# A change to a kernel

A Trainium2 kernel in raw Bass. Each change is traced through the code before it is run; then its result is given, and at the end why.

## The inputs

From the reference program:

~~~python
kernel_name = 'mk_gnn_resnorm_d4_gnn_r8_887f20'
~~~

The reference program's inputs, by name, type and shape:

~~~text
x: float32 [1250, 1024]
src: int32 [21250]
dst: int32 [21250]
L0_gnn_qmask: float32 [50, 60, 2]
L0_gnn_W1: float32 [1024, 512]
L0_gnn_b1: float32 [512]
L0_gnn_gate_w: float32 [4, 1024, 1]
L0_gnn_gate_b: float32 [4, 1]
L1_gnn_W_self0: float32 [1024, 1024]
L1_gnn_W_neigh0: float32 [1024, 1024]
L1_gnn_b0: float32 [1024]
L1_gnn_W_self1: float32 [1024, 1024]
L1_gnn_W_neigh1: float32 [1024, 1024]
L1_gnn_b1: float32 [1024]
L2_gnn_W: float32 [1024, 1024]
L2_gnn_a: float32 [1, 2048]
L3_gnn_W: float32 [1024, 1024]
L3_gnn_b: float32 [1024]
~~~

## The kernel

This version passes the check below. Parts that the changes do not touch are left out, as marked.

~~~python
import numpy as np
import concourse.bass as bass
from concourse import mybir
from contextlib import ExitStack
from dataclasses import dataclass
from itertools import accumulate
N, D, E = 1250, 1024, 21250
T = 125
NT = N // T
# ... lines 10 to 28 stand in the diff
X0_AT = [2 * k for k in range(8)]
X_FROM = 16
X_UNITS = 64
X_AT = [X_FROM + u * (NC - X_FROM) // X_UNITS for u in range(X_UNITS)]
X_END = [X_AT[8 * n + 7] for n in range(8)]
@dataclass
# ... lines 35 to 41 left out
class Waiter:
    def __init__(self, eng):
        self.eng, self.seen = eng, {}
    def wait_ge(self, sem, v):
        if v > self.seen.get(id(sem), 0):
            self.eng.wait_ge(sem, v)
            self.seen[id(sem)] = v
# ... lines 49 to 71 left out
def numbered(*kinds):
    at = [j for j, job in enumerate(JOBS) if job.kind in kinds]
    return at, {j: i for i, j in enumerate(at)}
# ... lines 75 to 80 left out
for _j, _job in enumerate(JOBS):
    if _job.w >= 0:
        LAST_X[_job.w] = _j
FIRST_X = {h: next(j for j, job in enumerate(JOBS) if job.w == h) for h in LAST_X}
# ... lines 85 to 97 left out
FI = {j: i for i, j in enumerate(FJ)}
PJ = [j for j, job in enumerate(JOBS) if job.kind in ("gate", "att", "kept", "loop") or job.second]
PI = {j: i for i, j in enumerate(PJ)}
J0 = {k: next(j for j, job in enumerate(JOBS) if job.kind == "gate" and job.layer == k) for k in range(4)}
# ... lines 102 to 174 left out
def banks():
    idle, had, held, bank, before = list(range(6)), [None] * 6, {}, {}, {}
    for j, job in enumerate(JOBS):
        if job.kind == "x1":
            b = 4 + j % 2
            bank[j], before[j], had[b] = b, had[b], j
            continue
        b = idle.pop(0)
        bank[j], before[j] = b, had[b]
        had[b] = j
        if job.kind in ("mean", "self"):
# ... lines 186 to 188 left out
            else:
                idle += [bank[other], b] if JOBS[other].kind == "mean" else [b, bank[other]]
                had[bank[other]] = had[b] = j
        else:
            idle.append(b)
    return bank, before
# ... lines 195 to 197 left out
for _j, _job in enumerate(JOBS):
    if _job.second:
        PARTNER[_j] = next(i for i, o in enumerate(JOBS) if o.kind in ("mean", "self") and o.kind != _job.kind
                           and (o.d, o.half, o.layer) == (_job.d, _job.half, _job.layer))
W2_AT = {}
for _j, _job in enumerate(JOBS):
    if _job.layer == 1 and _job.half == 0 and (_job.kind == "self" or (_job.kind == "z" and _job.d > 3)):
        W2_AT[_j] = len(W2_AT)
def r_uses():
    of, by, n = {}, {}, 0
    for j, job in enumerate(JOBS):
# ... lines 209 to 220 left out
def tail_groups():
    of, all_ = {}, [6 + i % 2 for i in range(3 * NT + 1)]
    amid = {}
    for j, job in enumerate(JOBS):
# ... lines 225 to 253 left out
    TAIL_AT.setdefault(tail_turn(_j), []).append(_j)
AMID_AT = {tail_turn(j) + 1: j for j in AMID}
TAIL_FIRST = {j for j in FJ if finishes(j) == 1 or finishes(j) == 0 and j + 3 < LAST_GATE}
def same_bank_before(i):
    return next((k for k in range(i - 1, -1, -1) if GROUP_BANK[k] == GROUP_BANK[i]), None)
# ... lines 259 to 265 stand in the diff
    AXX = mybir.AxisListType.X
    FMAX = 3.0e38
    def dram(name, shape, dt):
        return nc.dram_tensor(name, shape, dt, kind="Internal").ap()
    a_d = dram("a_d", (NT, 128, NT * T), i16)
    at_d = dram("at_d", (NT, 128, NT * T), i16)
    x_d = [dram(f"x_d{i}", (NT, 128, D), f32) for i in range(3)]
    xT_d = [xT] + [dram(f"xT_d{i}", (NT, 128, 8 * T), f32) for i in range(1, 4)]
# ... lines 274 to 277 left out
    WHALF = [W1]
    for wn, wsf in ((Wn0, Ws0), (Wn1, Ws1)):
        for f in range(2):
            WHALF += [wn[:, f * HW:(f + 1) * HW], wsf[:, f * HW:(f + 1) * HW]]
    for w in (W2, W3):
# ... lines 283 to 285 left out
    with ctx:
        def sb(name, shape, dt, c=None):
            return (c or ctx).enter_context(nc.sbuf_tensor(name, shape, dt))
        def sem(name):
            return ctx.enter_context(nc.semaphore(name))
        te, ve, ac, po, sy = nc.tensor, nc.vector, nc.scalar, nc.gpsimd, nc.sync
# ... lines 292 to 299 left out
        ones = sb("ones", [128, 4], f32)
        half = sb("half", [128, 2 * NT], f32)
# ... lines 302 to 306 left out
        sm = sb("sm", [128, 16], f32)
# ... lines 308 to 316 left out
        bank = [ctx.enter_context(nc.psum_tensor(f"bank{i}", [128, HW], f32)) for i in range(8)]
# ... lines 318 to 321 left out
        GW = sb("GW", [128, 2, D], f32)
# ... lines 323 to 326 left out
        Ml = [sb("Ml0", [T, NT, T], fr)]
        TF = [sb(f"Tt{i}", [128, NT * T], f32) for i in range(2)]
        Tt = [t[0:T, :].rearrange("p (a c) -> p a c", c=T) for t in TF]
        ArF = [sb(f"Ar{i}", [128, NT, T], i16) for i in range(2)]
        Ar = [t[0:T, :, :] for t in ArF]
# ... lines 332 to 341 stand in the diff
        oL = [sb(f"oL{i}", [T, BATCH, T + 1], bf, ca) for i in range(2)]
        zz = sb("zz", [128, HW], bf, ca)
        Af = [sb(f"Af{i}", [T, NT, T], f32, ca) for i in range(2)]
        AF16 = [sb(f"A16{i}", [128, NT, T], i16, ca) for i in range(2)]
        AT16 = [sb(f"AT16{i}", [128, NT, T], i16, ca) for i in range(2)]
        A16 = [t[0:T, :, :] for t in AF16]
        ca.close()
# ... lines 349 to 361 left out
        STG = [ws[0][:], ws[1][:]] + [TF[i // 2][:, (i % 2) * HW:(i % 2) * HW + HW] for i in range(4)] + [u[:] for u in UF] + \
            [GW[:, 1, f * HW:(f + 1) * HW] for f in range(2)] + [XB[:, f * HW:(f + 1) * HW] for f in range(2)]
        d_edge, d_gb, d_b = sem("d_edge"), sem("d_gb"), sem("d_b")
        d_stage = [sem(f"d_stage{i}") for i in range(12)]
        d_xs = [sem(f"d_xs{i}") for i in range(2)]
        d_ar = [sem(f"d_ar{i}") for i in range(2)]
        d_t = [sem(f"d_t{i}") for i in range(2)]
        d_m = [sem(f"d_m{i}") for i in range(3)]
        d_r = [sem(f"d_r{i}") for i in range(4)]
        d_gw = [sem(f"d_gw{i}") for i in range(2)]
        d_yl = [sem(f"d_yl{i}") for i in range(2)]
        d_ul = [sem(f"d_ul{i}") for i in range(2)]
        d_a = [sem(f"d_a{i}") for i in range(2)]
        d_at = [sem(f"d_at{i}") for i in range(2)]
        d_xt = [sem(f"d_xt{i}") for i in range(2)]
        d_xo = [sem(f"d_xo{i}") for i in range(2)]
        d_ol = [sem(f"d_ol{i}") for i in range(2)]
        d_or = [sem(f"d_or{i}") for i in range(2)]
        s_pad, s_p, s_zz = sem("s_pad"), sem("s_p"), sem("s_zz")
        s_pool0, s_flag, s_a16, s_ok, s_ol, s_ch, s_ev = (sem(n) for n in (
            "s_pool0", "s_flag", "s_a16", "s_ok", "s_ol", "s_ch", "s_ev"))
        s_deg, s_rstd = sem("s_deg"), sem("s_rstd")
        s_xh, s_xl, s_wh, s_wl = (sem(n) for n in ("s_xh", "s_xl", "s_wh", "s_wl"))
        s_tanh, s_sum, s_leak, s_exp, s_mul = (sem(n) for n in ("s_tanh", "s_sum", "s_leak", "s_exp", "s_mul"))
        s_mh, s_ml, s_half, s_diag = (sem(n) for n in ("s_mh", "s_ml", "s_half", "s_diag"))
        s_mm, s_ms, s_tt, s_te = (sem(n) for n in ("s_mm", "s_ms", "s_tt", "s_te"))
        s_zh, s_zl, s_g, s_post, s_pq = (sem(n) for n in ("s_zh", "s_zl", "s_g", "s_post", "s_pq"))
# ... lines 389 to 394 stand in the diff
        gS, gP = sem("gS"), sem("gP")
        own = {"v": 0, "a": 0, "p": 0}
        def chain(e, ins):
            own[e] += 1
            ins.then_inc(s_own[e], 1)
        def t_release(q, j):
# ... lines 401 to 403 left out
            if JOBS[j].kind == "att":
                q.wait_ge(s_half, JOBS[j].d + 1)
# ... lines 406 to 426 left out
        def build_over(q):
            q.wait_ge(s_ch, NC)
# ... lines 429 to 489 left out
        def sync_program(_):
            q = Waiter(sy)
            def stage(g):
                h, k = divmod(g, 8)
                stage_free(q, g)
                sy.dma_start(STG[staging(g)], WHALF[h][k * 128:(k + 1) * 128, :]).then_inc(d_stage[staging(g)], 16)
# ... lines 496 to 510 left out
            def load_r(i, src):
                r_release(q, i - 4)
                sy.dma_start(RF[i % 4][:], src).then_inc(d_r[i % 4], 16)
            def load(j):
                job = JOBS[j]
                if job.kind in ("x1", "z", "self"):
# ... lines 517 to 527 left out
                    sy.dma_start(xs[i % 2][:], src.rearrange("p (k n) -> p k n", k=8)).then_inc(d_xs[i % 2], 16)
                    return
                if job.kind == "mean" and job.d == 0:
                    f, l = job.half, job.layer - 1
                    prev = next((o for o in range(j - 1, -1, -1) if JOBS[o].second), None)
                    load_bias((b0, bb1)[l][f * HW:(f + 1) * HW], prev)
                if job.kind == "loop" and job.d == 0:
                    prev = next(o for o in range(j - 1, -1, -1) if o in PI)
                    load_bias(b3[job.half * HW:(job.half + 1) * HW], prev)
                if job.kind == "gate" and job.d == 5 and job.layer < 2:
                    load_gate(job.layer + 2)
                if job.kind == "kept":
                    t_release(q, T_BEFORE[j])
                    m_stored(q, ATT[job.d])
                    sy.dma_start(TF[t_slot(j)][:], m_d[job.d]).then_inc(d_t[t_slot(j)], 16)
# ... lines 543 to 558 left out
                sy.dma_start(ArF[i % 2][:], src).then_inc(d_ar[i % 2], 16)
            def store_left(d):
                q.wait_ge(s_pu, d + 1)
                q.wait_ge(d_ul[d % 2], 16 * (d // 2))
                sy.dma_start(ul_d[d], UF[d % 2][:]).then_inc(d_ul[d % 2], 16)
            def late(j):
                job = JOBS[j]
                if j == LAST_GATE + 2:
                    q.wait_ge(s_post, PI[J0[3]])
                    for i in range(2):
                        sy.dma_start(GW[:, i, :], a2[0:1, i * D:(i + 1) * D].partition_broadcast(128)
                                     .rearrange("p o c -> p (o c)")).then_inc(d_gw[i], 16)
                if j in W2_AT:
# ... lines 572 to 574 left out
                    sy.dma_start(RF[i % 4][:], W2[k * 128:(k + 1) * 128, h * HW:(h + 1) * HW]).then_inc(d_r[i % 4], 16)
                    return
                if j + 2 < NJ and JOBS[j + 2].kind == "att":
                    o = j + 2
                    q.wait_ge(s_mul, mul_done(o))
                    sy.dma_start(m_d[JOBS[o].d], T3[t_slot(o)]).then_inc(d_m[JOBS[o].d % 3], 16)
# ... lines 581 to 598 left out
            def result(j):
# ... lines 600 to 604 left out
                sy.dma_start(o[0:120, :], r[0:120, :]).then_inc(d_or[0], 16)
                sy.dma_start(o[120:T, :], r[120:T, :]).then_inc(d_or[1], 16)
            def store_x1(d):
                q.wait_ge(s_g, d + 1)
                q.wait_ge(d_yl[d % 2], 16 * (d // 2))
                sy.dma_start(yl_d[d], GF[:, d, :]).then_inc(d_yl[d % 2], 16)
            def store_counts(b):
                q.wait_ge(s_a16, b + 1)
                q.wait_ge(d_a[b % 2], 16 * (b // 2))
                sy.dma_start(a_d[b].rearrange("p (a c) -> p a c", c=T), AF16[b % 2][:]).then_inc(d_a[b % 2], 16)
                q.wait_ge(s_te, at_group(b, 2) + 1)
# ... lines 616 to 622 stand in the diff
            load(1)
            sy.dma_start(GB[:], gb.rearrange("k o -> o k").partition_broadcast(128).rearrange("p o k -> p (o k)")) \
                .then_inc(d_gb, 16)
            load_bias(b1, None)
            load_gate(0)
            load_gate(1)
# ... lines 629 to 654 left out
        def tensor_program(_):
            q = Waiter(te)
            big = {}
            def x_part(j, k, upper=True):
                job, i = JOBS[j], XI[j]
                o = bank[BANK[j]][0:T, :]
# ... lines 661 to 668 left out
                if upper:
                    te.matmul(o, xh[i % 2][:, k, :], wh[s][:], start=(k == 0), stop=False)
                te.matmul(o, xh[i % 2][:, k, :], wl[s][:], start=False, stop=False)
                m = te.matmul(o, xl[i % 2][:, k, :], wh[s][:], start=False, stop=(k == 7))
                if k == 7:
                    m.then_inc(s_mm, 1)
            def x0_upper(k):
                q.wait_ge(s_xh, 1)
                q.wait_ge(s_wh, k + 1)
                te.matmul(bank[BANK[0]][0:T, :], xh[0][:, k, :], wh[k][:], start=(k == 0), stop=False)
# ... lines 679 to 683 left out
            def attention_row(j):
# ... lines 685 to 691 left out
                te.transpose(bank[b][0:T, 0:T], PQ[0][1][:, d:d + 1].to_broadcast([T, T]), ident[0:T, 0:T]) \
                    .then_inc(s_tt, 1)
            def at_part(b, n):
# ... lines 695 to 699 left out
                for k in range(u, w):
                    m = te.transpose(bank[6 + i % 2][0:T, (k - u) * T:(k - u + 1) * T], Af[b % 2][:, k, :],
# ... lines 702 to 730 left out
            def build():
                q.wait_ge(s_pool0, 3)
                q.wait_ge(s_zz, 1)
                q.wait_ge(s_flag, 1)
                te.matmul(bank[7][0:1, 0:1], sm[0:T, 1:2], ones[0:T, 0:1], start=True, stop=True).then_inc(s_row, 1)
                q.wait_ge(s_flag, 2)
# ... lines 737 to 757 left out
                with nc.body("pe_general", valid_engines=[te.engine]):
                    te.sem_inc(gP, 1)
                    for t in range(NT):
                        for b in range(3 * t, 3 * t + 3):
                            zeroed(b, False)
                            w = NT * (BLOCK[b][1] - BLOCK[b][0])
                            with te.Fori(0, NC) as c:
                                te.wait_ge(gS, 2)
                                te.sem_clear(gS)
                                te.matmul(bank[b % 4][0:T, 0:w], oL[0][:, 0, 0:T], oK[0][:, 0:w], start=False,
# ... lines 768 to 776 left out
                    te.br("pe_counted")
# ... lines 778 to 785 left out
            def m_product(j):
                job, i = JOBS[j], MI[j] % 3
                o = bank[BANK[j]][0:T, :]
# ... lines 789 to 792 left out
                for n, s in enumerate(order):
# ... lines 794 to 798 left out
                    te.matmul(o, Mh[i][:, s, :], zh, start=(n == 0), stop=False)
                    if full:
                        te.matmul(o, Mh[i][:, s, :], zl, start=False, stop=False)
                        q.wait_ge(s_ml, part)
                        m = te.matmul(o, Ml[i][:, s, :], zh, start=False, stop=(n == NT - 1))
                    else:
                        if s == NT - 1:
                            q.wait_ge(s_ml, part)
                            with te.If(big["v"] > 0):
                                for r in range(NT):
                                    te.matmul(o, Ml[i][:, r, :], z_tile(z + r)[0], start=False, stop=False)
                        m = te.matmul(o, Mh[i][:, s, :], zl, start=False, stop=(s == NT - 1))
# ... lines 811 to 815 left out
            def last_product():
# ... lines 817 to 824 left out
                for n, (u, w) in enumerate(PARTS):
                    o = bank[LAST_BANKS[n]][0:T, u:w]
                    for s in range(NT):
                        zh, zl = z_tile(z + s)
                        te.matmul(o, Mh[i][:, s, :], zh[:, u:w], start=(s == 0), stop=False)
                        if s == NT - 1:
                            with te.If(big["v"] > 0):
                                for r in range(NT):
                                    te.matmul(o, Ml[i][:, r, :], z_tile(z + r)[0][:, u:w], start=False, stop=False)
                        m = te.matmul(o, Mh[i][:, s, :], zl[:, u:w], start=False, stop=(s == NT - 1))
                    m.then_inc(s_part, 1)
            def row_sums(j):
                d = JOBS[j].d
                q.wait_ge(s_half, d + 1)
# ... lines 839 to 848 stand in the diff
                n = 0
                for i, what, b in GROUPS[j]:
                    prev = same_bank_before(i)
                    if prev is not None:
                        q.wait_ge(s_te, prev + 1)
# ... lines 854 to 859 left out
                    if what == "row":
                        q.wait_ge(s_post, PI[j] + 1)
                        col = PQ[(job.layer + 1) % 2][0]
                        te.transpose(bank[b][0:T, 0:T], col[:, job.d:job.d + 1].to_broadcast([T, T]), ident[0:T, 0:T]) \
                            .then_inc(s_tt, 1)
                        continue
                    if what == "wc":
                        q.wait_ge(s_wc, 1)
                        a, g = divmod(job.d, 2)
                        for k in range(4):
                            m = te.transpose(bank[b][:, k * 128:(k + 1) * 128],
                                             WC[:, a, 4 * g + k:4 * g + k + 1].to_broadcast([128, 128]), ident[:, :])
# ... lines 872 to 879 left out
                    for k in range(4):
                        m = te.transpose(bank[b][:, k * T:(k + 1) * T], src[:, (4 * n + k) * 128:(4 * n + k + 1) * 128],
# ... lines 882 to 885 left out
            for j in range(NT - 1, NJ + 3):
# ... lines 887 to 900 left out
                if j == J0[0]:
                    q.wait_ge(s_flag, 3)
                    q.wait_ge(s_g, NT)
                    te.matmul(bank[5][0:1, 0:1], sm[0:T, 3:4], ones[0:T, 0:1], start=True, stop=True).then_inc(s_row, 1)
                if j == J0[0] + 4:
                    q.wait_ge(s_flag, 4)
                    big["v"] = te.value_load(flags[0:1, 1:2], min_val=0, max_val=T)
        def scalar_program(_):
# ... lines 909 to 948 left out
            def tanh(j, blocks):
# ... lines 950 to 953 left out
                q.wait_ge(s_pad, 6)
# ... lines 955 to 978 left out
            def exps(j):
                q.wait_ge(s_leak, JOBS[j].d + 1)
                ac.activation(Tt[t_slot(j)], Tt[t_slot(j)], ACT.Exp, scale=-1.0).then_inc(s_exp, 1)
            def z_upper(i, n, src, scale):
                if scale is None:
                    ac.copy(z_tile(i)[0], src).then_inc(s_zh, 1)
                else:
                    ac.activation(z_tile(i)[0], src, ACT.Copy, scale=scale[:, n:n + 1]).then_inc(s_zh, 1)
            def post(j):
# ... lines 988 to 1001 left out
                elif job.kind in ("att", "kept"):
# ... lines 1003 to 1006 left out
                    ac.activation(U[0], p, ACT.Relu, scale=RS[:, d:d + 1]).then_inc(s_elu, 1)
                    ac.activation(U[1], p, ACT.Exp, scale=RS[:, d:d + 1]).then_inc(s_elu, 1)
            def apply(j):
# ... lines 1010 to 1019 left out
                q.wait_ge(s_pad, 8)
# ... lines 1021 to 1032 left out
                ac.activation(X[:, HW:D], right, ACT.Identity, bias=m[:, 5:6], scale=m[:, 3:4]).then_inc(s_xo, 1)
# ... lines 1034 to 1047 left out
            def tail(j):
# ... lines 1049 to 1051 left out
                for i, what, b in GROUPS[j]:
                    q.wait_ge(s_tt, i + 1)
                    if what == "wc":
                        a, g = divmod(job.d, 2)
                        q.wait_ge(s_w2, 16)
                        ac.copy(GW[:, a, g * HW:(g + 1) * HW], bank[b][:]).then_inc(s_te, 1)
# ... lines 1058 to 1079 left out
            def attention_row(j):
# ... lines 1081 to 1084 left out
                ac.copy(PB[:, JOBS[AMID_AT[j]].d, :], bank[b][0:T, 0:T]).then_inc(s_te, 1)
# ... lines 1086 to 1105 left out
            def counts_whole(t):
# ... lines 1107 to 1109 left out
                q.wait_ge(s_pad, 2)
                ac.copy(A16[t % 2], Af[t % 2][:]).then_inc(s_a16, 1)
            def counts_turned(t):
                for n, (u, w) in enumerate(COLS3):
# ... lines 1114 to 1117 left out
                    q.wait_ge(s_pad, 4)
                    ac.activation(AT16[t % 2][0:T, u:w, :], bank[6 + i % 2][0:T, 0:(w - u) * T]
                                  .rearrange("p (a c) -> p a c", c=T), ACT.Copy, accum_out=DEG3[:, t, n:n + 1]).then_inc(s_te, 1)
            ac.dma_start(ei[:, 1, :], ed).then_inc(d_edge, 16)
# ... lines 1122 to 1128 left out
            for t in range(NT):
# ... lines 1130 to 1135 left out
                if t == 1:
                    q.wait_ge(s_pad, 4)
                    slab_split(q, 5)
                    for i in range(2):
                        ac.copy(TF[i][96:128, :], zz[96:128, 0:1].to_broadcast([32, NT * T])).then_inc(s_pad, 1)
# ... lines 1141 to 1197 left out
        def vector_program(_):
            q = Waiter(ve)
            big = {}
            def mine():
                q.wait_ge(s_own["v"], own["v"])
# ... lines 1203 to 1206 left out
            def second(j):
                job = JOBS[j]
                if job.kind in ("x1", "z", "self"):
# ... lines 1210 to 1215 left out
                    ve.tensor_tensor(xl[i % 2][:], xs[i % 2][:], xh[i % 2][:].bitcast(f32), ALU.subtract).then_inc(s_xl, 1)
# ... lines 1217 to 1219 left out
                if job.kind in ("mean", "loop"):
                    M = Ar[AI[j] % 2]
                    with ve.If(big["v"] > 0):
                        ve.tensor_tensor(Ml[i % 3][:], M[:], Mh[i % 3][:].bitcast(f32), ALU.subtract).then_inc(s_ml, 1)
                    with ve.Else():
                        ve.sem_inc(s_ml, 1)
                else:
                    M = Tt[t_slot(j)]
                    ve.tensor_tensor(Ml[i % 3][:], M[:], Mh[i % 3][:].bitcast(f32), ALU.subtract).then_inc(s_ml, 1)
            def second_part(j, part):
                i, blocks = MI[j], blocks_of(j, part)
                q.wait_ge(s_mh, m_done(j) - (part == EARLY))
                ve.tensor_tensor(Ml[i % 3][:, blocks, :], Tt[t_slot(j)][:, blocks, :],
                                 Mh[i % 3][:, blocks, :].bitcast(f32), ALU.subtract).then_inc(s_ml, 1)
            def times(j, part=None):
# ... lines 1235 to 1237 left out
                if job.kind == "gate":
                    q.wait_ge(s_tanh, e_early(j) if part == EARLY else e_done(j))
                    ve.tensor_tensor(t[:, blocks, :], t[:, blocks, :], Ar[a % 2][:, blocks, :], ALU.mult).then_inc(s_mul, 1)
                else:
                    q.wait_ge(s_exp, job.d + 1)
                    ve.scalar_tensor_tensor(t, t, FMAX, Ar[a % 2][:], ALU.min, ALU.mult).then_inc(s_mul, 1)
# ... lines 1244 to 1252 left out
            def leak(j):
                t = Tt[t_slot(j)]
                q.wait_ge(s_sum, JOBS[j].d + 1)
                ve.scalar_tensor_tensor(t, t, 0.1, t, ALU.mult, ALU.max).then_inc(s_leak, 1)
            def row_scale(j):
                d = JOBS[j].d
                q.wait_ge(s_row, 2 + d + 1)
# ... lines 1260 to 1268 left out
            def z_lower(i, n, src, scale):
                zh, zl = z_tile(i)
                q.wait_ge(s_zh, i + 1)
                if scale is None:
                    ve.tensor_tensor(zl, src, zh.bitcast(f32), ALU.subtract).then_inc(s_zl, 1)
                else:
                    ve.scalar_tensor_tensor(zl, src, scale[:, n:n + 1], zh.bitcast(f32), ALU.mult,
                                            ALU.subtract).then_inc(s_zl, 1)
            def gates(i, src, slot, last):
# ... lines 1278 to 1281 left out
                ve.tensor_tensor_reduce(out=GS[:, 0:HW], in0=src, in1=GW[0:T, slot, HW:D], scale=1.0, scalar=0.0,
                                        op0=ALU.mult, op1=ALU.add, accum_out=PQ[slot][1][:, n:n + 1]).then_inc(s_q, 1)
# ... lines 1284 to 1293 left out
            def stats(j, right):
# ... lines 1295 to 1303 left out
                ve.tensor_scalar(m[:, 2:3], m[:, 1:2], 1e-5, None, ALU.add).then_inc(s_post, 1)
            def apply_right(j):
                d, r = JOBS[j].d, R[R_OF[j][0] % 4]
                q.wait_ge(s_rstd, FI[j] + 1)
                ve.tensor_scalar(r, r, mv[:, d, 3:4], mv[:, d, 5:6], ALU.mult, ALU.add).then_inc(s_xr, 1)
            def last_post():
# ... lines 1310 to 1327 left out
                ve.tensor_scalar(m[:, 2:3], m[:, 1:2], 1e-5, None, ALU.add).then_inc(s_post, 1)
# ... lines 1329 to 1336 left out
                ve.tensor_scalar(m[:, 5:6], m[:, 0:1], m[:, 3:4], -1.0, ALU.mult, ALU.mult).then_inc(s_rstd, 1)
                apply_right(j)
            def after_apply(j):
# ... lines 1340 to 1350 left out
                ve.tensor_tensor_reduce(out=GS[:], in0=XO[i % 2][:], in1=GW[0:T, 1, :], scale=1.0, scalar=0.0,
                                        op0=ALU.mult, op1=ALU.add, accum_out=PQ[0][0][:, d:d + 1]).then_inc(s_pq, 1)
            def post(j):
# ... lines 1354 to 1360 left out
                elif job.kind == "gate":
# ... lines 1362 to 1365 left out
                    ve.scalar_tensor_tensor(G[:, d, :], p, DIS[:, d:d + 1], G[:, d, :], ALU.mult, ALU.add).then_inc(s_g, 1)
# ... lines 1367 to 1379 left out
                elif job.kind in ("mean", "self"):
# ... lines 1381 to 1392 left out
                    if job.layer == 1:
                        ve.tensor_tensor(u, u, ps, ALU.add).then_inc(s_post, 1)
# ... lines 1395 to 1399 left out
                    if job.half == 0:
                        ve.tensor_tensor(G[:, d, :], u, R[r % 4], ALU.add).then_inc(s_post, 1)
                    else:
                        chain("v", ve.tensor_tensor(R[r % 4], u, R[r % 4], ALU.add))
                        stats(j, R[r % 4])
                elif job.kind in ("att", "kept"):
# ... lines 1406 to 1409 left out
                    chain("v", ve.scalar_tensor_tensor(U[0], U[1], 1.0, U[0], ALU.min, ALU.add))
# ... lines 1411 to 1414 left out
                    ins = ve.scalar_tensor_tensor(o, U[0], -1.0, R[r % 4], ALU.add, ALU.add)
# ... lines 1416 to 1420 left out
                elif job.kind == "loop":
# ... lines 1422 to 1429 left out
                    chain("v", ve.scalar_tensor_tensor(u, p, D3[:, d:d + 1], B[0:T, :], ALU.mult, ALU.add))
# ... lines 1431 to 1434 left out
                    ins = ve.scalar_tensor_tensor(o, u, 0.0, R[r % 4], ALU.max, ALU.add)
                    if f == 0:
# ... lines 1437 to 1440 left out
                        else:
                            for n, (a, b) in enumerate(PARTS):
# ... lines 1443 to 1446 left out
            def w2_step(j):
# ... lines 1448 to 1452 left out
                for i in range(2):
                    q.wait_ge(d_gw[i], 16 * 3)
                    mine()
                    ins = ve.tensor_tensor_reduce(out=GS2[:], in0=RF[r % 4][:], in1=GW[:, i, h * HW:(h + 1) * HW], scale=1.0, scalar=0.0,
                                                  op0=ALU.mult, op1=ALU.add, accum_out=WP[:, h, i, k:k + 1])
# ... lines 1458 to 1461 left out
                if g == 15:
                    q.wait_ge(s_w2, g + 1)
                    mine()
                    ve.tensor_tensor(WC[:], WP[:, 0, :, :], WP[:, 1, :, :], ALU.add).then_inc(s_wc, 1)
            def x1_post(d):
# ... lines 1467 to 1472 left out
                ve.tensor_tensor(G[:, d, :], bank[BANK[d]][0:T, :], B[0:T, :], ALU.add).then_inc(s_g, 1)
                q.wait_ge(s_g, d + 1)
                gates(d, G[:, d, :], 0, s_p)
            def large():
                mine()
                chain("v", ve.reduce_max(sm[0:T, 2:3], DEG[:], AXX))
                mine()
                ve.tensor_scalar(sm[0:T, 3:4], sm[0:T, 2:3], 4096.0, None, ALU.is_gt).then_inc(s_flag, 1)
            def large_known():
                q.wait_ge(s_row, 2)
                ve.tensor_copy(flags[0:1, 1:2], bank[5][0:1, 0:1]).then_inc(s_flag, 1)
                q.wait_ge(s_flag, 4)
# ... lines 1485 to 1514 stand in the diff
            def low_part(i):
                if i >= 2:
# ... lines 1517 to 1523 stand in the diff
                    q.wait_ge(s_ch, c - RING + 1)
                n = NT * (WIN[c][1] + 1 - WIN[c][0])
                ve.tensor_scalar(oK[c % RING][:, 0:n], iot[:, 0:n], kb[:, c:c + 1], None, ALU.is_equal).then_inc(s_ok, 1)
            def build():
                q.wait_ge(s_flag, 2)
                v = ve.value_load(flags[0:1, 0:1], min_val=0, max_val=T)
                before, mark = dict(q.seen), dict(own)
                with ve.If(v < 1):
                    for c in range(HEAD, NC):
# ... lines 1533 to 1538 left out
                        for n in range(NT - 1):
                            if c == X_AT[8 * n] - 8 if n < 8 else c == NC - 8:
# ... lines 1541 to 1545 left out
                            degrees(0, 5)
                        if c in (150, 155, 160):
                            d = (150, 155, 160).index(c)
                            z_lower(d, d, G[:, d, :], DIS)
                after, q.seen = q.seen, before
                own.update(mark)
# ... lines 1552 to 1557 stand in the diff
                    for t in range(NT):
                        for b in range(3 * t, 3 * t + 3):
                            w = NT * (BLOCK[b][1] - BLOCK[b][0])
# ... lines 1561 to 1569 stand in the diff
                        if t < 7:
                            x1_post(t)
                        if t == 5:
                            degrees(0, 5)
                        if t == 8:
                            for d in range(3):
# ... lines 1576 to 1589 left out
            def degrees(u, w):
                q.wait_ge(s_te, at_group(w - 1, 2) + 1)
                chain("v", ve.reduce_sum(DEG[:, u:w], DEG3[:, u:w, :], AXX))
                mine()
                chain("v", ve.tensor_scalar(DD[:, 0, u:w], DEG[:, u:w], 1.0, None, ALU.max))
                chain("v", ve.tensor_scalar(DD[:, 1, u:w], DEG[:, u:w], 1.0, None, ALU.add))
# ... lines 1596 to 1655 left out
        def gpsimd_program(_):
            q = Waiter(po)
            def mine():
                q.wait_ge(s_own["p"], own["p"])
            def rsqrt(o, v, tmp, exponent):
                chain("p", po.tensor_tensor(o, v, exponent, ALU.pow))
                mine()
                chain("p", po.tensor_tensor(tmp, o, o, ALU.mult))
                mine()
                chain("p", po.tensor_tensor(tmp, tmp, v, ALU.mult))
                mine()
                chain("p", po.tensor_scalar(tmp, tmp, -0.5, 1.5, ALU.mult, ALU.add))
                mine()
                return po.tensor_tensor(o, o, tmp, ALU.mult)
            def ahead(j):
# ... lines 1671 to 1676 left out
                if job.layer == 1:
# ... lines 1678 to 1680 left out
                    po.tensor_tensor(UF[d % 2][:], RF[r[0] % 4][:], RF[r[1] % 4][:], ALU.add).then_inc(s_pu, 1)
                else:
                    q.wait_ge(s_zl, 3 * NT + d + 1)
                    q.wait_ge(s_post, PI[j] + 1)
                    po.tensor_tensor(G[:, d, :], R[r[0] % 4], G[:, d, :], ALU.add).then_inc(s_pu, 1)
            def second(j):
# ... lines 1687 to 1690 left out
                s = GW[0:T, d % 2, 0:5 * T].rearrange("p (a c) -> p a c", c=T)
                q.wait_ge(s_mul, mul_done(j))
                if d >= 2:
                    q.wait_ge(s_row, 2 + d - 1)
                chain("p", po.tensor_tensor(s, t[:, 0:5, :], t[:, 5:10, :], ALU.add))
# ... lines 1696 to 1702 stand in the diff
                i = FI[j]
                m = mv[:, JOBS[j].d, :]
                if i >= NT:
                    q.wait_ge(s_xo, i - NT + 1)
                q.wait_ge(s_post, PI[j] + 1)
                if j == NJ - 1:
                    po.tensor_tensor(m[:, 3:4], m[:, 2:3], half[0:T, 0:1], ALU.pow).then_inc(s_root, 1)
                    return
                chain("p", rsqrt(m[:, 3:4], m[:, 2:3], m[:, 4:5], half[0:T, 0:1]))
                mine()
                po.tensor_scalar(m[:, 5:6], m[:, 0:1], m[:, 3:4], -1.0, ALU.mult, ALU.mult).then_inc(s_rstd, 1)
            def rsqrt_degrees(u, w, n):
# ... lines 1715 to 1721 stand in the diff
            po.affine_select(out=ident[:], in_=ident[:], compare_op=ALU.not_equal, fill=1.0, base=0,
                             pattern=[[-1, 128]], channel_multiplier=1).then_inc(s_pool0, 1)
# ... lines 1724 to 1732 stand in the diff
                for i in FIRST_AT.get(j, []):
                    second(i)
                if j == J0[0]:
                    build_over(q)
                    q.wait_ge(s_deg, 4)
                    for i, t in enumerate(XF):
                        po.memset(t[96:128, :], 0.0).then_inc(s_pad, 1)
                        q.wait_ge(s_pad, 7 + i)
# ... lines 1741 to 1749 left out
_OUTS = [((N, D), "float32")]
def kernel(**inputs):
    import numpy as _np
    import concourse.bacc as _bacc
    from concourse import mybir as _mybir
    from concourse.bass_utils import run_bass_kernel_spmd as _run
# ... lines 1756 to 1769 stand in the diff
        "W2": get["L2_gnn_W"], "a2": get["L2_gnn_a"], "W3": get["L3_gnn_W"], "b3": get["L3_gnn_b"],
    }
    args, named = [], {}
    for name, a in arrays.items():
        a = _np.ascontiguousarray(a)
# ... lines 1775 to 1777 left out
    gnn_program(nc, *args, o)
    r = _run(nc, [named], core_ids=[0])
    return r.results[0]["out_0"]
~~~

## The check

Each version is built for the chip and then run in the instruction-level simulator with its race detector on. The run must end, and the outputs must be finite and agree with the reference within bounds. A version can fail by a data race, a semaphore race, a deadlock, NaN or inf, wrong values, a read of memory that it has not written, or a refusal by the build. The simulator fills memory that was never written with NaN and refuses most reads of bytes that still belong to an earlier tile.

## Change 1, to the kernel above

~~~diff
--- before.py
+++ after.py
@@ -10,19 +10,21 @@
 NC = E // T
 HW = 512
 PER = E // N
-MARGIN = 250
+REACH = 18
 RING = 8
 BATCH = 10
 HEAD = 4
 HINT = 30
 PAIRS = (T + 1) // 2
+ZERO = NT * REACH
+WHOLE = 12582912.0
 NSLOT = 8
 PARTS = ((0, HW // 2), (HW // 2, HW))
 CUTS = ((0, 42), (42, 84), (84, 125))
 BLOCK = [(T * b + u, T * b + w) for b in range(NT) for u, w in CUTS]
 NB = len(BLOCK)
 KEYS = 42 * NT
-WIN = [(max(0, (T * c - MARGIN) // PER), min(N - 1, (T * c + T - 1 + MARGIN) // PER)) for c in range(NC)]
+WIN = [(round((T * c + T // 2) / PER) - REACH, round((T * c + T // 2) / PER) + REACH) for c in range(NC)]
 SPAN = [[b for b in range(NB) if BLOCK[b][0] <= hi and lo < BLOCK[b][1]] for lo, hi in WIN]
 C_FIRST = [min(c for c in range(NC) if b in SPAN[c]) for b in range(NB)]
 C_LAST = [max(c for c in range(NC) if b in SPAN[c]) for b in range(NB)]
@@ -259,7 +261,7 @@
 STORES = [j for j in range(NJ) if any(w not in ("row", "rows", "wc") for _, w, _ in GROUPS[j])]
 WC_GROUPS = [i for j in range(NJ) for i, w, _ in GROUPS[j] if w == "wc"]
 STORE = {j: i for i, j in enumerate(STORES)}
-def gnn_program(nc, xT, x, es, ed, win, W1, b1, gw, gb, Ws0, Wn0, b0, Ws1, Wn1, bb1, W2, a2, W3, b3, out):
+def gnn_program(nc, xT, x, es, ed, W1, b1, gw, gb, Ws0, Wn0, b0, Ws1, Wn1, bb1, W2, a2, W3, b3, out):
     f32, fr, bf, f16 = mybir.dt.float32, mybir.dt.float32r, mybir.dt.bfloat16, mybir.dt.float16
     i16, i32 = mybir.dt.int16, mybir.dt.int32
     ALU, ACT = mybir.AluOpType, mybir.ActivationFunctionType
@@ -332,10 +334,7 @@
         PB = sb("PB", [T, NT, T], f32)
         ca = ExitStack()
         ei = sb("ei", [T, 2, NC], i32, ca)
-        ef = sb("ef", [T, 2, NC], f32, ca)
-        wn_ = sb("wn_", [T, 3, NC], i16, ca)
-        wt = sb("wt", [T, 2, NC], f32, ca)
-        hi, lo, key, kb = (sb(n, [T, NC], f32, ca) for n in ("hi", "lo", "key", "kb"))
+        mid, off, hi, lo, key, kb = (sb(n, [T, NC], f32, ca) for n in ("mid", "off", "hi", "lo", "key", "kb"))
         lo16 = sb("lo16", [T, NC, 2], f16, ca)
         iot = sb("iot", [T, KEYS], f16, ca)
         oK = [sb(f"oK{i}", [T, KEYS], bf, ca) for i in range(RING)]
@@ -389,6 +388,7 @@
         s_xr = sem("s_xr")
         s_xo, s_relu, s_rs, s_elu, s_w2, s_wc = (sem(n) for n in ("s_xo", "s_relu", "s_rs", "s_elu", "s_w2", "s_wc"))
         s_row, s_q, s_pu = (sem(n) for n in ("s_row", "s_q", "s_pu"))
+        s_whole = sem("s_whole")
         s_part = sem("s_part")
         s_root = sem("s_root")
         s_own = {n: sem(f"s_own_{n}") for n in ("v", "a", "p")}
@@ -616,7 +616,6 @@
                 q.wait_ge(d_at[b % 2], 16 * (b // 2))
                 sy.dma_start(at_d[b].rearrange("p (a c) -> p a c", c=T), AT16[b % 2][:]).then_inc(d_at[b % 2], 16)
             sy.dma_start(ei[:, 0, :], es).then_inc(d_edge, 16)
-            sy.dma_start(wn_[:], win.rearrange("p (a c) -> p a c", a=3)).then_inc(d_edge, 16)
             load(0)
             for g in range(8):
                 stage(g)
@@ -839,10 +838,8 @@
                 if d >= 2:
                     q.wait_ge(s_rs, d - 1)
                 q.wait_ge(s_te, 3 * NT + 1 + len(AMID) + sum(1 for o in range(j) for _ in GROUPS[o]))
-                for c in range(2):
-                    m = te.matmul(bank[6 + d % 2][0:T, 0:1], GW[0:T, d % 2, c * T:(c + 1) * T], ones[0:T, 0:1],
-                                  start=(c == 0), stop=(c == 1))
-                m.then_inc(s_row, 1)
+                te.matmul(bank[6 + d % 2][0:T, 0:1], GW[0:T, d % 2, 0:T], ones[0:T, 0:1], start=True, stop=True) \
+                    .then_inc(s_row, 1)
             def tail(j):
                 job = JOBS[j]
                 f = finishes(j)
@@ -1485,30 +1482,31 @@
                 big["v"] = ve.value_load(flags[0:1, 1:2], min_val=0, max_val=T)
             def prologue():
                 ve.memset(zz[:], 0.0).then_inc(s_zz, 1)
-                q.wait_ge(d_edge, 48)
-                chain("v", ve.tensor_copy(ef[:], ei[:]))
-                mine()
-                chain("v", ve.tensor_tensor(wt[:, 0, :], wn_[:, 0, :], ef[:, 1, :], ALU.subtract))
-                chain("v", ve.tensor_tensor(wt[:, 1, :], ef[:, 1, :], wn_[:, 1, :], ALU.subtract))
-                mine()
-                chain("v", ve.reduce_max(sm[0:T, 0:1], wt[:].rearrange("p a c -> p (a c)"), AXX))
-                mine()
-                ve.tensor_scalar(sm[0:T, 1:2], sm[0:T, 0:1], 0.0, None, ALU.is_gt).then_inc(s_flag, 1)
-                chain("v", ve.tensor_scalar(hi[:], ef[:, 0, :], 1.0 / T, -62.0 / T, ALU.mult, ALU.add))
-                mine()
-                chain("v", ve.tensor_scalar(lo[:], hi[:], 12582912.0, None, ALU.add))
-                mine()
-                chain("v", ve.tensor_scalar(hi[:], lo[:], -12582912.0, None, ALU.add))
+                for t in AF16 + AT16:
+                    ve.memset(t[96:128, :, :], 0.0).then_inc(s_pad, 1)
+                q.wait_ge(s_pool0, 1)
+                chain("v", ve.tensor_scalar(mid[:], iot[:, ZERO:ZERO + NC], float(T) / PER, float(T // 2) / PER, ALU.mult,
+                                            ALU.add))
+                mine()
+                chain("v", ve.tensor_scalar(mid[:], mid[:], WHOLE, -WHOLE, ALU.add, ALU.add))
+                mine()
+                q.wait_ge(d_edge, 32)
+                chain("v", ve.tensor_tensor(off[:], ei[:, 1, :], mid[:], ALU.subtract))
+                mine()
+                chain("v", ve.tensor_tensor_reduce(out=key[:], in0=off[:], in1=off[:], scale=1.0, scalar=0.0, op0=ALU.mult,
+                                                   op1=ALU.max, accum_out=sm[0:T, 0:1]))
+                mine()
+                ve.tensor_scalar(sm[0:T, 1:2], sm[0:T, 0:1], REACH * REACH + 0.5, None, ALU.is_gt).then_inc(s_flag, 1)
+                chain("v", ve.tensor_scalar(hi[:], ei[:, 0, :], 1.0 / T, -62.0 / T, ALU.mult, ALU.add))
+                mine()
+                chain("v", ve.tensor_scalar(hi[:], hi[:], WHOLE, -WHOLE, ALU.add, ALU.add))
                 mine()
                 q.wait_ge(s_row, 1)
                 ve.tensor_copy(flags[0:1, 0:1], bank[7][0:1, 0:1]).then_inc(s_flag, 1)
-                chain("v", ve.scalar_tensor_tensor(lo[:], hi[:], -float(T), ef[:, 0, :], ALU.mult, ALU.add))
-                chain("v", ve.scalar_tensor_tensor(key[:], ef[:, 1, :], float(NT), hi[:], ALU.mult, ALU.add))
-                mine()
-                chain("v", ve.tensor_copy(lo16[:], lo[:].unsqueeze(2).to_broadcast([T, NC, 2])))
-                chain("v", ve.tensor_tensor(kb[:], key[:], wn_[:, 2, :], ALU.subtract))
-                mine()
-                q.wait_ge(s_pool0, 1)
+                chain("v", ve.scalar_tensor_tensor(lo16[:], hi[:].unsqueeze(2).to_broadcast([T, NC, 2]), -float(T),
+                                                   ei[:, 0, :].unsqueeze(2).to_broadcast([T, NC, 2]), ALU.mult, ALU.add))
+                chain("v", ve.scalar_tensor_tensor(kb[:], off[:], float(NT), hi[:], ALU.mult, ALU.add))
+                mine()
                 low_part(0)
                 for c in range(HEAD):
                     key_part(c)
@@ -1517,7 +1515,7 @@
                     q.wait_ge(s_ch, BATCH * (i - 1))
                 ve.tensor_tensor(oL[i % 2][:].rearrange("p c (l k) -> p c l k", k=2),
                                  lo16[:, BATCH * i:BATCH * (i + 1), :].unsqueeze(2).to_broadcast([T, BATCH, PAIRS, 2]),
-                                 iot[:, 0:2 * PAIRS].rearrange("p (l k) -> p l k", k=2).unsqueeze(1)
+                                 iot[:, ZERO:ZERO + 2 * PAIRS].rearrange("p (l k) -> p l k", k=2).unsqueeze(1)
                                  .to_broadcast([T, BATCH, PAIRS, 2]), ALU.is_equal).then_inc(s_ol, 1)
             def key_part(c):
                 if c >= RING:
@@ -1552,6 +1550,9 @@
                 with ve.Else():
                     q.wait_ge(s_ol, 1)
                     q.wait_ge(s_ok, HEAD)
+                    ve.scalar_tensor_tensor(lo[:], hi[:], -float(T), ei[:, 0, :], ALU.mult, ALU.add).then_inc(s_whole, 1)
+                    ve.scalar_tensor_tensor(key[:], ei[:, 1, :], float(NT), hi[:], ALU.mult, ALU.add).then_inc(s_whole, 1)
+                    ve.wait_ge(s_whole, 2)
                     for g in range(8):
                         slab(g)
                     second(0)
@@ -1561,9 +1562,9 @@
                             with ve.Fori(0, NC) as c:
                                 ve.wait_ge(gP, 1)
                                 ve.sem_clear(gP)
-                                ve.tensor_scalar(oL[0][:, 0, 0:T], iot[:, 0:T], lo[:, bass.ds(c, 1)], None,
+                                ve.tensor_scalar(oL[0][:, 0, 0:T], iot[:, ZERO:ZERO + T], lo[:, bass.ds(c, 1)], None,
                                                  ALU.is_equal).then_inc(gS, 1)
-                                ve.tensor_scalar(oK[0][:, 0:w], iot[:, 0:w], float(NT * BLOCK[b][0]), key[:, bass.ds(c, 1)],
+                                ve.tensor_scalar(oK[0][:, 0:w], iot[:, 0:w], float(NT * BLOCK[b][0] + ZERO), key[:, bass.ds(c, 1)],
                                                  ALU.add, ALU.is_equal).then_inc(gS, 1)
                         if t < 8:
                             second(t + 1)
@@ -1696,7 +1697,9 @@
                 mine()
                 chain("p", po.tensor_tensor(s[:, 0:2, :], s[:, 0:2, :], s[:, 2:4, :], ALU.add))
                 mine()
-                po.tensor_tensor(s[:, 0, :], s[:, 0, :], s[:, 4, :], ALU.add).then_inc(s_half, 1)
+                chain("p", po.tensor_tensor(s[:, 0, :], s[:, 0, :], s[:, 4, :], ALU.add))
+                mine()
+                po.tensor_tensor(s[:, 0, :], s[:, 0, :], s[:, 1, :], ALU.add).then_inc(s_half, 1)
             def soon(j):
                 if finishes(j) is None:
                     return
@@ -1715,7 +1718,7 @@
                 q.wait_ge(s_deg, n)
                 rsqrt(DR[:, :, u:w], DD[:, :, u:w], DT[:, :, u:w], half[0:T, :].rearrange("p (a c) -> p a c", a=2)[:, :, u:w]) \
                     .then_inc(s_deg, 1)
-            po.iota(iot[:], [[1, KEYS]], base=0, channel_multiplier=0, allow_small_or_imprecise_dtypes=True) \
+            po.iota(iot[:], [[1, KEYS]], base=-ZERO, channel_multiplier=0, allow_small_or_imprecise_dtypes=True) \
                 .then_inc(s_pool0, 1)
             chain("p", po.memset(ident[:], 0.0))
             mine()
@@ -1724,9 +1727,6 @@
             po.memset(ones[:], 1.0).then_inc(s_pool0, 1)
             chain("p", po.memset(half[:], -0.5))
             mine()
-            for i, t in enumerate(AF16 + AT16):
-                po.memset(t[96:128, :, :], 0.0).then_inc(s_pad, 1)
-                q.wait_ge(s_pad, i + 1)
             rsqrt_degrees(0, 5, 1)
             rsqrt_degrees(5, NT, 3)
             for j in range(NT - 1, NJ + 3):
@@ -1756,14 +1756,11 @@
     nc = _bacc.Bacc("TRN2", target_bir_lowering=False, num_devices=1, dynamic_dma_scratch_size=4096)
     get = {k: _np.asarray(v) for k, v in inputs.items()}
     x = get["x"]
-    win = _np.array([[lo for lo, hi in WIN], [hi for lo, hi in WIN], [NT * lo for lo, hi in WIN]], _np.int16)
-    win = _np.tile(win.reshape(1, 3 * NC), (T, 1))
     arrays = {
         "xT": x.reshape(NT, T, 8, 128).transpose(0, 3, 2, 1).reshape(NT, 128, 8 * T),
         "x": _np.pad(x, ((0, 3), (0, 0))),
         "es": get["src"].reshape(NC, T).T,
         "ed": get["dst"].reshape(NC, T).T,
-        "win": win,
         "W1": get["L0_gnn_W1"], "b1": get["L0_gnn_b1"], "gw": get["L0_gnn_gate_w"], "gb": get["L0_gnn_gate_b"],
         "Ws0": get["L1_gnn_W_self0"], "Wn0": get["L1_gnn_W_neigh0"], "b0": get["L1_gnn_b0"],
         "Ws1": get["L1_gnn_W_self1"], "Wn1": get["L1_gnn_W_neigh1"], "bb1": get["L1_gnn_b1"],
~~~

### Trace

**1. The diff, hunk by hunk.**
- Constants: `REACH=18`, `ZERO=180`, `WHOLE`; `WIN` becomes centre ±18, unclipped.
- The `win` argument goes.
- SBUF: `ef`, `wn_`, `wt` go; `mid`, `off` come.
- `s_whole` is new.
- Sync loses one DMA on `d_edge`.
- `row_sums`: two matmuls become one, over `GW[.., 0:T]`.
- `prologue`: pad memsets move to Vector; centre, offset, flag, `hi`, `lo16`, `kb` are computed anew.
- `low_part` and the general loop shift their `iot` indices.
- The `Else` branch computes `lo` and `key`.
- Pool `second` gains an add; the iota base becomes -180; Pool loses its `s_pad` memsets of `AF16 + AT16`.
- Host: `win` is removed.

**2. Window numbers.**
T=125, PER=17, NC=170, NT=10, KEYS=420.
- c=0: 62/17=3.65, centre 4, window -14..22.
- c=100: 12562/17=738.94, centre 739, window 721..757.
- c=169: 21187/17=1246.3, centre 1246, window 1228..1264.

Width is always 37, so `n = NT*(WIN[c][1]+1-WIN[c][0])` is 370, inside 420. The old window was 720..757 for c=100, so the coverage is nearly unchanged.

**3. Do negative or over-large ends break `SPAN` or the matmul slices?**
For c=0, `BLOCK[b][0] <= 22 and -14 < BLOCK[b][1]` gives block 0 only. For c=169 it gives the block ending at 1250 only. Blocks are 41 or 42 wide, so a 37-wide window meets at most two, and four banks (`b % 4`) are enough. The counting matmul's slice is left out. The old windows already crossed block edges on both sides, so that slice had to be cut at either edge of a block. The same cut handles -14 and 1264. This is an inference, not a printed line.

**4. Does the key meet the right column?**
`kb = off*NT + hi`, with off in -18..18 and hi in 0..9, so it spans -180..189. `iot[:, 0:370]` holds -180..189. The matching column is kb+180 = (dst-centre+18)*10+hi = (dst-lo)*10+hi, the old layout. Float16 holds these integers exactly. `low_part` uses `iot[:, ZERO:ZERO+126]`, values 0..125, indices 180..305. `mid` uses indices 180..349. All are inside 420.

**5. Does the device centre equal Python's?**
`mid` is c*125/17 + 62/17 in fp32, then `+WHOLE, -WHOLE`. Fractions are multiples of 1/17, and the nearest to a half is 8/17, 0.029 away, so fp32 error near 1e-4 cannot flip it. No tie exists, as 17 is odd. The two adds now sit in one instruction. The Trainium skill says VectorE computes in fp32 and each slice is an fp32 ALU, so the first add rounds to a whole number before the second. For `hi`, (src-62)/125 has fractions up to 0.496, 0.004 from the half, which is safe for values up to 10. For src=1249: 9.496 rounds to 9. This holds.

**6. Flag.**
`tensor_tensor_reduce` squares `off` and takes the maximum from 0.0 into `sm[0:T, 0:1]`. Squares are at most about 1.6 million, exact in fp32. `REACH*REACH + 0.5` is 324.5: 18 gives 324 (no flag), 19 gives 361 (flag). Padding is not involved. The PE waits `s_flag >= 1` before reading `sm[0:T,1:2]`, and the increment still sits on its writer. `op1=ALU.max` is new for this call; the other calls use add. The Trainium skill does not say it is excluded.

**7. Operand types.**
`ei` int32 is read directly with fp32 `mid` and `hi`. Integer inputs are converted to fp32, exact below 2^24. The old code mixed `wn_` int16 with fp32 in `tensor_tensor`, so mixed inputs build. `lo16` float16 receives -62..62, exact; it is an elementwise result, not an accumulation.

**8. Order inside `prologue`.**
- `mid` reads `iot` after `s_pool0 >= 1`; the iota is Pool's first incrementer.
- `mine()` follows the first `mid` write and the in-place rounding.
- `q.wait_ge(d_edge, 32)` matches the two remaining 16s, `es` on sync and `ed` on scalar; 32 is the full sum.
- `off` is followed by `mine()` before the squares; the squares by `mine()` before `is_gt`.
- `hi` is followed by `mine()` twice, so `lo16` and `kb` read it finished; `mine()` covers both before `low_part(0)` and `key_part(0)`.

No read-after-write is left bare.

**9. `s_pad`, now from Vector.**
Four memsets add 1..4 with no wait between. Scalar waits 2 before `A16` and 4 before `AT16` and before adding 5 and 6. Could the wait for 2 be met by the wrong memsets? VectorE is a strict FIFO, and the `HEAD` calls of `key_part` likewise increment `s_ok` back to back. The order is `AF16[0], AF16[1], AT16[0], AT16[1]`, so 2 means both `AF16`. Pool used to know 1..4 by its own waits; now its memset adding 7 comes after `s_deg 4`. That needs `degrees`, which waits `s_te` through block 9's turned groups, written by Scalar after t=1, itself after `s_pad >= 4` and its two copies. Pool's later waits for 7 and 8 are thus fed only by its own memsets. The start partition 96 with 32 partitions is a whole quadrant.

**10. General branch.**
`lo` and `key` are written with `s_whole` 1 and 2, and `ve.wait_ge(s_whole, 2)` needs both. `key`'s earlier writer, the square, was waited for. Using `s_whole` keeps `own` intact for the reset by `own.update(mark)`. The compare adds `NT*BLOCK[b][0] + ZERO` to -180.., giving NT*BLOCK[b][0] onwards, against dst*10+hi. `iot[:, ZERO:ZERO+T]` is 0..124 against `lo`. Wait: `lo16` ranges -62..62 only if hi rounded to nearest of src/125.

**11. Correction to steps 7 and 10.**
`hi` rounds (src-62)/125, which is the floor of src/125: src=124 gives 0.496, hence 0. So lo = src-125*hi is 0..124, exact in float16, and matches the 0..124 iota in both paths.

**12. `row_sums` and `second`.**
Slices: 0:2 += 2:4, then 0 += 4, then 0 += 1, each after `mine()`. Slice 0 holds all ten, and `GW[0:T, d % 2, 0:T]` is that slice. Only the last add carries `s_half`, so the PE starts after it. One matmul with `start=True, stop=True` adds one to `s_row`, as before; `2 + d + 1` still counts. Reuse of `GW` at d>=2 waits `s_row`, which now comes after the single matmul's read.

**13. Space and aliasing.**
Per partition 3740 bytes leave and 1360 arrive, so `ca` shrinks. Tiles allocated after `ca.close()` now lie over different early tiles. Their waits in `build_over` and the staging releases are partly left out; the visible one waits `s_ch NC`, after all counting matmuls. Could a later tile be written while `mid` or `off` is live? Both die before the first `key_part`, so they add no late reader. The shift under `A16`/`AT16` remains unseen.

**14. Forecast.**
No fault follows from the printed lines. The riskiest new access is the merged rounding pair feeding `hi` and `mid`, closed by fp32 arithmetic at each ALU stage; next are the moved `s_pad` increments, closed by Vector's FIFO and `q.wait_ge(s_deg, 4)`. Leftover risk is in the unseen aliasing waits and the `max` reduction. The version is expected to pass.

Verdict before the run: it passes the check (chance of passing: 80 in 100).

### Result

The version passed the check. It also gave the right result on a Trainium2 chip.

## Why change 1 passed

A near version failed with a data race:

~~~text
RaceCondition: Single-core race (core 0)
READ(half) without proper synchronization with prior op WRITE(half) which is Pool instruction #10, but this READ is only synchronized with Pool instructions through #9.
Prior Instruction I-16765 :  PL Memset out=[dt.float32@half_set:[[20, 128], [1, 20]]] mode=Const constant=3204448256  update:S[s_own_p]++1
Current Instruction I-16767 :  PL TensorTensor wait:S[s_deg]>=1 out=[dt.float32@DD1_set:[[20, 125], [10, 2], [1, 5]]] in=[dt.float32@DD0_set:[[20, 125], [10, 2], [1, 5]], dt.float32@half_set:[[20, 125], [10, 2], [1, 5]]] op=AluOpType.pow  update:S[s_own_p]++1
  F
~~~

From that version to this one:

~~~diff
--- before.py
+++ after.py
@@ -1727,4 +1727,5 @@
             po.memset(ones[:], 1.0).then_inc(s_pool0, 1)
             chain("p", po.memset(half[:], -0.5))
+            mine()
             rsqrt_degrees(0, 5, 1)
             rsqrt_degrees(5, NT, 3)
~~~

The place where this most easily breaks is Pool's start. The change deletes the loop of `po.memset(t[96:128, :, :], 0.0)` with its `q.wait_ge(s_pad, i + 1)`, so only `mine()` now stands between `chain("p", po.memset(half[:], -0.5))` and `rsqrt_degrees(0, 5, 1)`. Its first `pow` reads `half`. The kept `mine()` waits for the memset's own increment of `s_own_p`.

The near version lacks only that `mine()`. The message names the pair: the Memset I-16765, Pool instruction #10, writes `half`, and the TensorTensor I-16767 reads it, synchronized only through #9. Its `S[s_deg]>=1` reports Vector's degrees and says nothing of the memset. The rule applied is the message's: program order on Pool does not order a read after a write. In the kernel before the change, `mine()` also stood there, and the removed `s_pad` waits followed it.

The GPSIMD page asks for a wait where a different core wrote the partitions. Here both operands start at partition 0, so each core reads what it wrote; chip harm from the near version is unproven and was not run.

The arithmetic holds too: a window of 37 nodes gives `kb` from -180 to 189, matched by `iot[:, 0:370]` with base -180.

The trace in hindsight. The forecast was right, by steps 2, 4, 5, 8 and 12: recounted, widths, index ranges, rounding margins, Vector waits and the sum of ten slices hold. Step 7 is false in one sentence: "`lo16` float16 receives -62..62"; `hi` is the floor of src/125, so the range is 0..124. Step 10 puts that range in doubt, and step 11 corrects it.

The trace has a gap: step 9 follows Pool's `s_pad` counts but never asks what orders the `half` memset before `rsqrt_degrees`, the one place the near version broke.

Step 3's cut of the matmul slice and step 13's aliasing waits rested on left-out lines. The pass settles them for the simulated inputs, and the legality of `op1=ALU.max`. Whether the general branch ran is not shown.

To carry over. When a block of Pool instructions and its semaphore waits is removed, find the instructions that become neighbours, and check that a wait that covers the writer, or an explicit drain, still stands before the first read, as `mine()` does for `half`.
